# A change to a kernel

A Trainium2 kernel in raw Bass. Each change is traced through the code before it is run; then its result is given, and at the end why.

## The inputs

From the reference program:

~~~python
kernel_name = 'mk_audio_tower_d2_tok_audfeat768_r4_24239d'
~~~

The reference program's inputs, by name, type and shape:

~~~text
x: float32 [4, 64, 750]
L0_tok_w_t3: float32 [1, 4, 3]
L0_tok_b_t3: float32 [1]
L0_tok_w_c3: float32 [1, 4, 3]
L0_tok_b_c3: float32 [1]
L0_tok_w_t5: float32 [1, 4, 5]
L0_tok_b_t5: float32 [1]
L0_tok_w_c5: float32 [1, 4, 5]
L0_tok_b_c5: float32 [1]
L0_tok_w_t7: float32 [1, 4, 7]
L0_tok_b_t7: float32 [1]
L0_tok_w_c7: float32 [1, 4, 7]
L0_tok_b_c7: float32 [1]
L0_attn_Wq: float32 [192, 192]
L0_attn_Wk: float32 [192, 192]
L0_attn_Wv: float32 [192, 192]
L0_attn_Wo: float32 [192, 192]
L0_ffn_norm_w: float32 [192]
L0_ffn_router_w: float32 [8, 192]
L0_ffn_gate_w: float32 [8, 384, 192]
L0_ffn_up_w: float32 [8, 384, 192]
L0_ffn_down_w: float32 [8, 192, 384]
L1_attn_wq: float32 [192, 768]
L1_attn_wk: float32 [192, 768]
L1_attn_wv: float32 [192, 768]
L1_attn_wproj: float32 [768, 192]
L1_attn_bproj: float32 [192]
L1_attn_rk_v: float32 [30, 64]
L1_attn_rk_h: float32 [30, 64]
L1_attn_rv_v: float32 [30, 64]
L1_attn_rv_h: float32 [30, 64]
L1_ffn_Ws: float32 [192, 8]
L1_ffn_bs: float32 [8]
L1_ffn_W1: float32 [8, 192, 768]
L1_ffn_b1: float32 [8, 768]
L1_ffn_W2: float32 [8, 768, 192]
L1_ffn_b2: float32 [8, 192]
~~~

## The kernel

This version passes the check below. Parts that the changes do not touch are left out, as marked.

~~~python
import itertools
import numpy as np
import concourse.bass as bass
from concourse import mybir
from contextlib import ExitStack
F32 = mybir.dt.float32
F32R = mybir.dt.float32r
I32 = mybir.dt.int32
U32 = mybir.dt.uint32
ALU = mybir.AluOpType
ACT = mybir.ActivationFunctionType
AX = mybir.AxisListType
B, D, L = 4, 64, 750
KS = (3, 5, 7)
E = len(KS) * D
# ... lines 16 to 72 left out
        self.eng, self.sem, self.n = eng, sem, 0
# ... lines 74 to 88 left out
NE, SLOT = 8, 128
BEHIND = 5
BELOW = 23424
def token_mixer_and_attention(nc, keep, A, h, ident, W4, st, w1, wr, row):
    ctx = ExitStack()
    with ctx:
        def sb(name, shape, dt=F32):
            return ctx.enter_context(nc.sbuf_tensor(name, shape, dt))
        def sem(name):
            return keep.enter_context(nc.semaphore(name))
# ... lines 99 to 172 left out
        s_w1, s_wh = [sem(f"s_w1_{e}") for e in range(NE)], sem("s_wh")
# ... lines 174 to 211 left out
        def _(pool):
# ... lines 213 to 239 left out
            for j in range(3):
                pool.wait_ge(s_w4hi, j + 1)
                pool.tensor_tensor(w4[:, j, 1, :], raw[:, j, 0, :], w4[:, j, 0, :].bitcast(F32), ALU.subtract
                                   ).then_inc(s_w4lo, 1)
                pool.wait_ge(s_w4lo, 2 * j + 1)
                pool.tensor_tensor(w4[0:64, j, 3, :], raw[0:64, j, 1, :], w4[0:64, j, 2, :].bitcast(F32), ALU.subtract
# ... lines 246 to 398 left out
        def _(act):
# ... lines 400 to 433 left out
            def round_weights(e):
# ... lines 435 to 437 left out
                nc.scalar.activation(w1[0:64, e, 2, :], w1[0:64, e, 3, :].bitcast(F32), ACT.Copy).then_inc(s_wh, 1)
# ... lines 439 to 483 left out
        def _(dve):
# ... lines 485 to 488 left out
            def rest_of_weights(e, part):
                dve.wait_ge(s_wh, (e - BEHIND) % NE + 1)
                if part == 0:
                    v.tensor_tensor(w1[:, e, 1, :], w1[:, e, 1, :].bitcast(F32), w1[:, e, 0, :].bitcast(F32),
                                    ALU.subtract)
                else:
                    v.tensor_tensor(w1[0:64, e, 3, :], w1[0:64, e, 3, :].bitcast(F32), w1[0:64, e, 2, :].bitcast(F32),
                                    ALU.subtract)
# ... lines 497 to 532 left out
            link(v.tensor_tensor(rtc[:, 0, :], rtc[:, 0, :], bm[0:D, 0, :], ALU.subtract))
# ... lines 534 to 554 left out
            link(v.tensor_tensor(ag, hg, mg.unsqueeze(2).broadcast_to([P, NT, 3]), ALU.subtract))
# ... lines 556 to 584 left out
            rest_of_weights(5, 0)
# ... lines 586 to 594 left out
            rest_of_weights(5, 1)
            for b in range(B):
# ... lines 597 to 605 left out
                rest_of_weights(one, 0)
                rest_of_weights(one, 1)
                if two is not None:
                    rest_of_weights(two, 0)
# ... lines 610 to 614 left out
                if two is not None:
                    rest_of_weights(two, 1)
# ... lines 617 to 626 left out
                    dve.wait_ge(s_yt, t - 1)
                link(v.reciprocal(rden[:, t % 2, :], ps[t % 2][0:P, E:E + H0]))
                v.tensor_tensor(yn[:, t % 2, :].rearrange("p (h e) -> p h e", e=FEAT),
                                ps[t % 2][0:P, 0:E].rearrange("p (h e) -> p h e", e=FEAT),
                                rden[:, t % 2, :].unsqueeze(2).broadcast_to([P, H0, FEAT]), ALU.mult).then_inc(s_yn, 1)
                if t >= 2:
                    residual(t - 2)
                if t >= 4:
                    statistics(t - 4)
            residual(NT - 2)
            residual(NT - 1)
            for t in range(NT - 4, NT):
                statistics(t)
            dve.wait_ge(s_one, NT)
SLOT_BITS = SLOT.bit_length() - 1
# ... lines 642 to 648 stand in the diff
FIRST = ((0, 0), (0, 1), (1, 0), (2, 2), (2, 3))
ROUNDED_FIRST = ((0, 0), (1, 0), (2, 2), (0, 1), (2, 3))
BHI, BLO = 64, 65
NTOK = NT * P
ROW_PARTS = (slice(0, 112), slice(112, P))
class Moe:
    def __init__(self, name, top, width, gated):
        self.name, self.top, self.width, self.gated = name, top, width, gated
        self.tiles = (NT * P * top - NE) // SLOT + NE
        self.turns = (self.tiles - 2) // RING
        self.rest = self.tiles - RING * self.turns
        assert 2 <= self.rest
        self.cols = 2 * width if gated else width
        self.kc = width // 128
        self.wide = E if gated else 2 * E
# ... lines 664 to 670 left out
def moe(nc, keep, A, h, ident, cfg, out, st=None, w1=None, wr=None, row=None, room=None, share=None, Y=None,
# ... lines 672 to 674 left out
    with ctx:
        def sb(n, shape, dt=F32):
            return ctx.enter_context(nc.sbuf_tensor(f"{name}_{n}", shape, dt))
        def sem(n):
            return keep.enter_context(nc.semaphore(f"{name}_{n}"))
# ... lines 680 to 737 left out
        part = None if cfg.gated else sb("part", [P, PARTS, NT], BF16)
        prob = None if cfg.gated else sb("prob", [128, S])
        tile0 = None if cfg.gated else sb("tile0", [P, top, NT, S], BF16)
        with ExitStack() as first:
            xnT = first.enter_context(nc.sbuf_tensor(f"{name}_xnT", [96, 2 * GROUP, 2, P], F32))
            lgT = first.enter_context(nc.sbuf_tensor(f"{name}_lgT", [128, NT // GROUP, P], F32))
            bias_hi, bias_lo = (None if cfg.gated else first.enter_context(
                nc.sbuf_tensor(f"{name}_bias_{x}", [NE, cfg.cols], F32R)) for x in ("hi", "lo"))
        with ExitStack() as early:
            def table(n, shape, dt):
                return early.enter_context(nc.sbuf_tensor(f"{name}_{n}", shape, dt))
# ... lines 749 to 753 left out
        with ExitStack() as early:
            tileP = None if cfg.gated else early.enter_context(
                nc.sbuf_tensor(f"{name}_tileP", [P, NT, PARTS, S], BF16))
# ... lines 757 to 776 left out
        s_w1 = {} if cfg.gated else {e: sem(f"w1_{e}") for e in range(LOADED, NE)}
        s_wb, s_wh, s_wl, s_xo = (None if cfg.gated else sem(k) for k in ("wb", "wh", "wl", "xo"))
# ... lines 779 to 781 left out
        s_part, s_prob, s_b2, s_hr, s_wbr = (None if cfg.gated else sem(k) for k in ("part", "prob", "b2", "hr", "wbr"))
# ... lines 783 to 785 left out
        def _(sp):
            if not cfg.gated:
                sp.dma_start(wr[:], A[f"{name}_wr"]).then_inc(s_r, 16)
                sp.dma_start(row[:], A[f"{name}_row"].partition_broadcast(P)).then_inc(s_r, 16)
                sp.dma_start(bias_lo[:].bitcast(F32), A[f"{name}_b1"]).then_inc(s_wb, 16)
                for e in range(LOADED, NE):
# ... lines 792 to 807 left out
            if not cfg.gated:
                sp.wait_ge(s_wb, 18)
                for row_, part in ((BHI, bias_hi), (BLO, bias_lo)):
                    sp.dma_start(w1[row_:row_ + 1, :, 3, :].bitcast(F32), part[:].bitcast(F32)).then_inc(s_wbr, 16)
# ... lines 812 to 874 left out
                        pool.wait_ge(s_hr, RING * i + (j + 1))
                    n = RING * i + j
                    gather(j, take[:, n + RING:n + RING + 1])
                    pool.wait_ge(s_y, n + 2)
                    scatter(j, give[:, n:n + 1])
            for j in range(rest):
                n = RING * turns + j
                pool.wait_ge(s_y, n + 2)
                scatter(j, give[:, n:n + 1])
            for j in range(RING):
                pool.wait_ge(s_in[j], 16 * (turns + 1))
                pool.wait_ge(s_st[j], 16 * (turns + 1 + (j < rest)))
        @block.tensor
        def _(pe):
            def keep_running(n):
# ... lines 890 to 896 stand in the diff
                    if t >= GROUP:
                        pe.wait_ge(s_rc, t - GROUP + 1)
                    for k in range(2):
                        last = nc.tensor.transpose(psG[t % 2][0:96, t // 2 % 2, k * P:(k + 1) * P],
                                                   xn[:, t, 96 * k:96 * k + 96], ident[0:P, 0:P])
                    last.then_inc(s_rt, 1)
            def logits(g):
                pe.wait_ge(s_rc, GROUP * g + GROUP)
                if g == 0 and not cfg.gated:
                    pe.wait_ge(s_r, 32)
                if g >= 2:
                    pe.wait_ge(s_lc, g - 1)
                for k in range(2):
                    for z in range(GROUP):
                        last = nc.tensor.matmul((psY, psX)[g % 2][32 * z:32 * z + 32, 0:P], wr[:, k, :],
# ... lines 912 to 939 left out
                            keep_running(ahead_of["sums"])
                        pe.wait_ge(s_b, (k * NT + t) // LANES + 1)
                    if k == 0 and cfg.gated:
                        pe.wait_ge(s_wt, t + 1)
                    last = nc.tensor.matmul(psY[:, 0:2 * S], lane1[:, k, t, :],
                                            tile1[:, k, t, :, :].rearrange("p n s -> p (n s)"),
                                            start=(k == 0 and t == 0), stop=(k == top - 1 and t == NT - 1))
            last.then_inc(s_rank, 1)
            def to_columns(buf):
                nc.tensor.transpose(psX[:, 0:SLOT], xg[:, buf, 0:128], ident[:])
                last = nc.tensor.transpose(psX[0:64, SLOT:2 * SLOT], xg[:, buf, 128:E], ident[:])
                last.then_inc(s_xt, 1)
            def first_products(buf, e, order=FIRST):
                half = cfg.cols // 2
# ... lines 954 to 960 stand in the diff
                        last = nc.tensor.matmul(psG[buf][:, g, 0:half], tokens,
                                                w1[0:rows_, bass.ds(e, 1), k, g * half:(g + 1) * half].rearrange(
                                                    "d o f -> d (o f)"),
                                                start=(x == 0), stop=(x == len(FIRST) - 1))
                    last.then_inc(s_gu, 1)
            def probabilities():
                pe.wait_ge(s_part, 1)
                for t in range(NT):
                    last = nc.tensor.matmul(psY[:, 256:256 + PARTS * S], lane1[:, 0, t, :],
                                            tileP[:, t, :, :].rearrange("p n s -> p (n s)"),
                                            start=(t == 0), stop=(t == NT - 1))
                last.then_inc(s_prob, 1)
            for j in range(2):
                keep_running(ahead_of["second" if j else "gather"])
# ... lines 975 to 987 left out
            else:
                pe.wait_ge(s_wbr, 32)
                pe.wait_ge(s_wh, NE - LOADED)
# ... lines 991 to 1026 left out
        def _(act):
# ... lines 1028 to 1042 left out
            def round_weights(e):
# ... lines 1044 to 1046 left out
                nc.scalar.activation(w1[0:64, e, 2, :], w1[0:64, e, 3, :].bitcast(F32), ACT.Copy).then_inc(s_wh, 1)
# ... lines 1048 to 1067 left out
            if not cfg.gated:
                act.wait_ge(s_wb, 16)
                nc.scalar.activation(bias_hi[:], bias_lo[:].bitcast(F32), ACT.Copy).then_inc(s_wb, 1)
# ... lines 1071 to 1073 left out
            if not cfg.gated:
                for e in range(LOADED, NE):
# ... lines 1076 to 1093 left out
                        act.wait_ge(s_h, RING * i + (j + 1))
                        nc.scalar.activation(act_g[:], psG[j % 2][:, 0, 0:384], ACT.Silu).then_inc(s_sg, 1)
                    else:
                        act.wait_ge(s_gu, 2 * RING * i + (2 * j + 2))
                        act.wait_ge(s_ht, RING * i + (j + 1))
                        nc.scalar.activation(hid[:].rearrange("p (a f) -> p a f", a=2), psG[j % 2][:, :, 0:384],
                                             ACT.Gelu).then_inc(s_h, 1)
                    if j < ahead:
                        act.wait_ge(s_xt, RING * i + (j + 3))
                        columns(j % 2)
            for i in range(turns):
                turn(i, RING, RING)
            turn(turns, rest, rest - 2)
        @block.vector
        def _(dve):
# ... lines 1109 to 1115 stand in the diff
                                       w1[0:64, e, 2, :].bitcast(F32), ALU.mult, ALU.subtract).then_inc(s_wl, 1)
            def rest_of_tokens(i, j):
                dve.wait_ge(s_xh, RING * i + (j + 1))
                v.tensor_tensor(xT[:, j % 2, 1, :], psX[:, 0:SLOT], xT[:, j % 2, 0, :].bitcast(F32), ALU.subtract)
                v.tensor_tensor(xT[64:128, j % 2, 2, :], psX[0:64, SLOT:2 * SLOT],
                                xT[0:64, j % 2, 2, :].bitcast(F32), ALU.subtract).then_inc(s_xc, 1)
                if not cfg.gated:
                    v.tensor_copy(hres[:, j % RING, :], xg[:, j % RING, E:2 * E]).then_inc(s_hr, 1)
            def normalise(t):
                v.tensor_scalar(n[:, t, :], h[:, t, :], mv[:, t, 0:1], rstd[:, t:t + 1], ALU.subtract,
                                ALU.mult).then_inc(s_n, 1)
            if cfg.gated:
                for t in range(NT):
                    v.bn_aggr(mv[:, t, :], st[:, t, :]).then_inc(s_v, 1)
                link.n += NT
# ... lines 1131 to 1143 left out
                        dve.wait_ge(s_na, t // 2 + 1)
                    else:
                        dve.wait_ge(s_n, t // 2 + 1)
                    v.scalar_tensor_tensor(xn[:, t, :], n[:, t, :], msq[:, t:t + 1], row[:], ALU.mult,
                                           ALU.mult).then_inc(s_xn, 1)
                    if t % 2 == 0 and t + 3 < NT:
                        normalise(t + 3)
            else:
                def spread(b):
                    v.tensor_scalar(rstd[:, b * CH:(b + 1) * CH], mv[:, b * CH:(b + 1) * CH, 1], EPS, None, ALU.add
                                    ).then_inc(s_ln, 1)
                spread(B - 1)
                for b in range(B):
                    if b == B - 1:
                        dve.wait_ge(s_sd, 1)
# ... lines 1159 to 1164 stand in the diff
            for bank, lo, hi in ((psH[0:P, 0], 0, 4 * GROUP), (psY[0:P], 4 * GROUP, NT)):
                lps = bank[:, 0:32 * (hi - lo)].rearrange("p (t x) -> p t x", x=32)[:, :, 0:NE]
                if cfg.gated:
                    link(v.tensor_copy(lg[:, lo:hi, :], lps))
                else:
                    link(v.tensor_tensor(lg[:, lo:hi, :], lps, row[:].unsqueeze(1).broadcast_to([P, hi - lo, NE]),
                                         ALU.add))
            link(v.tensor_reduce(lm[:], lg[:], AX.X, ALU.max))
            v.tensor_tensor(lg[:], lg[:], lm[:].unsqueeze(2).broadcast_to([P, NT, NE]), ALU.subtract).then_inc(s_ls, 1)
            def divided():
                link(v.tensor_reduce(lm[:], lg[:], AX.X, ALU.add))
                link(v.reciprocal(lm[:], lm[:]))
                for k in range(top):
                    link(v.tensor_tensor(pe_[:, k, :], pe_[:, k, :], lm[:], ALU.mult))
            dve.wait_ge(s_ex, 1)
            pr = lg
            dve.wait_ge(s_z, 2)
            for k in range(top):
                link(v.tensor_reduce(pe_[:, k, :], pr[:], AX.X, ALU.max))
                link(v.tensor_tensor(tmp[:], pr[:], pe_[:, k, :].unsqueeze(2).broadcast_to([P, NT, NE]), ALU.is_equal))
                link(v.scalar_tensor_tensor(tmp[:].rearrange("p t e -> p (t e)"), tmp[:].rearrange("p t e -> p (t e)"),
                                            -float(NE), iotx[:].rearrange("p t e -> p (t e)"), ALU.mult, ALU.add))
                link(v.tensor_reduce(idx[:], tmp[:], AX.X, ALU.min))
                link(v.tensor_tensor(oh[:, k, :, :], tmp[:], idx[:].unsqueeze(2).broadcast_to([P, NT, NE]),
                                     ALU.is_equal))
                if k + 1 < top:
                    link(v.scalar_tensor_tensor(left[:].rearrange("p t e -> p (t e)"),
                                                oh[:, k, :, :].rearrange("p t e -> p (t e)"), -2.0,
                                                lg[:].rearrange("p t e -> p (t e)"), ALU.mult, ALU.add))
                    pr = left
            if top == 2:
# ... lines 1196 to 1202 stand in the diff
            link(v.tensor_tensor_scan(inc[:].rearrange(flat), ones[:], tot[:].rearrange(flat), 0.0, ALU.mult, ALU.add))
            link(v.tensor_tensor(exc[:], inc[:], tot[:], ALU.subtract))
            link(v.tensor_tensor(cnt[:], inc[:, :, NT - 1], exc[:, :, 0], ALU.subtract))
            link(v.tensor_tensor(big[:], cnt[:].unsqueeze(2).broadcast_to([128, NE, NT]),
                                 iot128[:].unsqueeze(1).broadcast_to([128, NE, NT]), ALU.is_gt))
            link(v.tensor_reduce(nt_[:], big[:], AX.X, ALU.add))
            link(v.tensor_tensor_scan(cum[:], ones[:, 0:NE], nt_[:], 0.0, ALU.mult, ALU.add))
            link(v.tensor_tensor(cnt[:], cum[:], nt_[:], ALU.subtract))
            link(v.scalar_tensor_tensor(cnt[:], cnt[:], float(SLOT), exc[:, :, 0], ALU.mult, ALU.subtract))
            link(v.tensor_tensor(exc[:], exc[:], cnt[:].unsqueeze(2).broadcast_to([128, NE, NT]), ALU.add))
            link(v.tensor_tensor(pos, exc[0:P].rearrange("p e t -> p t e"),
                                 psG[0][0:P, 0, 0:NT * NE].rearrange("p (t e) -> p t e", e=NE), ALU.add))
            for k in range(top):
                link(v.tensor_tensor(tmp[:], pos, oh[:, k], ALU.mult))
# ... lines 1217 to 1260 left out
            link(v.tensor_tensor(who[:, 1, :], who[:, 1, :], padrow[:], ALU.mult))
            link(v.tensor_tensor(who[:, 0, :], who[:, 0, :], who[:, 1, :], ALU.add))
            link(v.tensor_scalar(who[:, 0, :], who[:, 0, :], -1.0, None, ALU.add))
            v.tensor_copy(give[:], who[:, 0, :]).then_inc(s_pos, 1)
            def normal_added(b):
                at_ = slice(b * CH, (b + 1) * CH)
                v.tensor_tensor(h[:, at_, :], h[:, at_, :], n[:, at_, :], ALU.add)
            if cfg.gated:
                owners()
                normal_added(0)
                normal_added(1)
                rest_of_tokens(0, 0)
                normal_added(2)
                rest_of_tokens(0, 1)
# ... lines 1275 to 1284 stand in the diff
                        link(v.tensor_tensor(lm[:], pe_[:, 0, :] if x == 0 else lm[:], part[:, x, :], ALU.subtract))
                dve.wait_ge(s_wbr, 32)
                v.tensor_tensor(tileP[:], tile0[:, 0].unsqueeze(2).broadcast_to([P, NT, PARTS, S]),
# ... lines 1288 to 1294 stand in the diff
            v.sem_inc(s_h, 1)
            v.sem_inc(s_hc, 1)
            v.sem_inc(s_y, 1)
            def gated_hidden(i, j):
                dve.wait_ge(s_gu, 2 * RING * i + (2 * j + 2))
                dve.wait_ge(s_sg, RING * i + (j + 1))
                dve.wait_ge(s_ht, RING * i + (j + 1))
                v.tensor_tensor(hid[:], act_g[:], psG[j % 2][:, 1, 0:384], ALU.mult).then_inc(s_h, 1)
            def hidden_columns(i, j):
                dve.wait_ge(s_ht, RING * i + (j + 2))
                dve.wait_ge(s_c, RING * i + (j + 1))
                v.tensor_copy(hidT[:].rearrange("p (a f) -> p a f", a=nH), psH[:, :, 0:384]).then_inc(s_hc, 1)
            def turn(i, count, ahead):
                for j in range(count):
                    if j < ahead - (count < RING):
# ... lines 1310 to 1341 left out
def moe_inputs(f):
# ... lines 1343 to 1348 left out
    return {
# ... lines 1350 to 1355 left out
        "m1_w1": t(f["L1_ffn_W1"].transpose(1, 0, 2)),
# ... lines 1357 to 1361 left out
HG = 6
AHEAD = 8
QLO = 2
# ... lines 1365 to 1415 left out
    oh[NVG, 0] = oh[RH - 64 + GRID, 0] = 1
    oh[ONE - 64] = 1
    out["oh"] = oh
    ohv = oh.copy()
    ohv[ONE - 64] = 0
    ohv[DEN - 64] = 1
    out["ohT"] = np.ascontiguousarray(ohv.T.reshape(CH, P, 64).transpose(1, 0, 2))
    t = np.ascontiguousarray
    for k in "qkv":
        out["w" + k] = f["L1_attn_w" + k]
    out["wp"] = t(f["L1_attn_wproj"].reshape(NH // 2, 128, E).transpose(1, 0, 2))
    out["bp"] = f["L1_attn_bproj"]
    return {"a1_" + k: v for k, v in out.items()}
class Room:
# ... lines 1430 to 1440 stand in the diff
        turning = sb("turning", [128, GRID * NVG])
        vhi, vlo = sb("vhi", [P, CH, HG, 128], F32R), sb("vlo", [P, CH, HG, HD], F32R)
        hn = sb("hn", [128, 3, L + 2], F32R)
        with ExitStack() as early:
            by_column = early.enter_context(nc.sbuf_tensor("a1_by_column", [128, NPR, L], F32))
        PT = sb("PT", [P, 2, 2 * HP])
        Phi, Plo = sb("Phi", [P, 2, 2 * HP], F32R), sb("Plo", [P, 2, 2 * HP], F32R)
        nb = outs[0:P].rearrange("p a l -> p (a l)")[:, 0:CH * E].rearrange("p (c e) -> p c e", e=E)
        rdb = qhi[:].bitcast(F32)[:, 0:NPR, :]
        dcol = sb("dcol", [L // 10, HG, 10])
        oh = pairs[64:128, NPR - 1, 0:L]
        ohT = PT[:, 1, 0:CH * 64].rearrange("p (c d) -> p c d", d=64)
        st = PT[:, 0, 0:6 * NT].rearrange("p (t s) -> p t s", s=6)
        rstd = sb("rstd", [P, NT])
# ... lines 1455 to 1463 left out
                                                               for b in range(2)] + [[tokens(later[1], k) for k in range(2)]]
        self.all = (wq, wkv, wp, rqv, rqh, rv, bp, qhi, qlo, khi, klo, work, pairs, outs, turning, vhi, vlo, hn, PT, Phi, Plo, nb, rdb, dcol, oh, ohT, st, rstd, mv_, mean, nmx, mrow, by_column)
def window_attention(nc, keep, A, h, ident, W4, room, share, Y0, s_back, mv1, rstd1, w11, X1):
    ctx = ExitStack()
    with ctx:
        def sem(n):
            return keep.enter_context(nc.semaphore(f"a1_{n}"))
        (wq, wkv, wp, rqv, rqh, rv, bp, qhi, qlo, khi, klo, work, pairs, outs, turning, vhi, vlo, hn, PT, Phi, Plo, nb, rdb, dcol, oh, ohT, st, rstd, mv_, mean, nmx, mrow, by_column) = room.all
        psS = [ctx.enter_context(nc.psum_tensor(f"a1_S{i}", [128, 2, 512], F32)) for i in range(2)]
        psM = ctx.enter_context(nc.psum_tensor("a1_M", [128, 2, 512], F32))
        psO = ctx.enter_context(nc.psum_tensor("a1_O", [128, 2, 512], F32))
        s_bpw, s_turning = sem("bpw"), sem("turning")
        s_bp = sem("bp")
        s_wkv, s_wq, s_wp = sem("wkv"), sem("wq"), sem("wp")
# ... lines 1478 to 1484 stand in the diff
            "columns_rounded": 3,
            "columns_ready": 3,
            "k_product": 12,
            "khi_ready": 12,
            "klo_ready": 12,
            "q_product": 12,
            "pairs_ready": 12,
            "work_ready": 12,
            "v_product": 12,
            "vhi_ready": 12,
            "vlo_ready": 12,
            "table_product": 2 * NTS,
            "table_rows_act": 2 * NTS,
            "table_rows_dve": 2 * NTS,
# ... lines 1499 to 1505 left out
            "scores_ready": 72,
# ... lines 1507 to 1526 left out
        def waiter(eng, i):
            def wait(name, k):
                eng.wait_ge(sg[name], i * PER[name] + k)
            return wait
# ... lines 1531 to 1534 left out
        def _(sp):
# ... lines 1536 to 1552 left out
            def turn(i, last_batch):
                wait = waiter(sp, i)
                for half in range(2):
                    def max_row(u):
                        wait("max_row", u + 1)
                        sp.dma_start(qhi[ONE:ONE + 1, u % HG, :].bitcast(F32),
# ... lines 1559 to 1566 left out
                        sp.dma_start(rdens[two, 0:1].rearrange("h s -> s h"), dcol[L // 10 - 1:L // 10, two, 9],
                                     allow_slow_non_contiguous=True).then_inc(s_dw, 16)
                        sp.wait_ge(s_dw, (2 * i + half) * (32 * NPR) + 32 * (pr + 1))
                        for par in range(2):
                            sp.dma_start(rdb[64 * par:64 * par + 64, pr, 0:L],
                                         rdens[2 * pr + par, 0:L].partition_broadcast(64)).then_inc(s_db, 16)
                    u0 = half * HG
                    max_row(u0)
                    max_row(u0 + 1)
                    wait("row_scores", u0 * CH + AHEAD)
                    if not (half and last_batch):
                        load_keys_and_queries(1 - half)
                    sp.dma_start(wp[:], A["a1_wp"][:, half * NPR:(half + 1) * NPR]).then_inc(s_wp, 16)
                    if half and last_batch:
                        wait("k_product", 12)
# ... lines 1582 to 1588 stand in the diff
                        if u + 2 < u0 + HG:
                            max_row(u + 2)
                        wait("out_dve", u + 1)
                        sp.dma_start(dens[u % HG:u % HG + 1, 0:HP], work[DEN:DEN + 1, u % HG, 0:HP]).then_inc(s_dr, 16)
                        wait("out_act", u + 1)
                        sp.dma_start(dens[u % HG:u % HG + 1, HP:L], work[DEN:DEN + 1, u % HG, HP:L]
                                     ).then_inc(s_dr, 16)
                        if u % 2:
                            inverse(u % HG // 2)
                        if half and last_batch and u - u0 < B - 1:
                            waiter(sp, B - 2)("h_updated", 12)
                            b = u - u0
                            for ps in ROW_PARTS:
                                sp.dma_start(X1[b * L:(b + 1) * L, E:2 * E].rearrange("(c p) e -> p c e", p=P)[ps],
                                             h[ps, b * CH:(b + 1) * CH, :]).then_inc(s_next, 16)
                    if half == 0:
                        load_values(i, 1)
                    elif not last_batch:
# ... lines 1607 to 1613 left out
        def _(pool):
            for u in range(HG):
                pool.memset(klo[64:128, u].bitcast(F32), 0.0)
            for u in range(QLO):
                pool.memset(qlo[64:128, u].bitcast(F32), 0.0)
# ... lines 1619 to 1625 left out
            def queries_rest(i, half):
                wait = waiter(pool, i)
                for u in range(half * HG, half * HG + HG):
                    wait("qhi_ready", u + 1)
                    if u % HG >= QLO:
                        wait("scores_ready", (u - QLO + 1) * CH)
                    pool.tensor_tensor(qlo[0:ONE, u % HG % QLO, :], work[0:ONE, u % HG, 0:L],
                                       qhi[0:ONE, u % HG, :].bitcast(F32), ALU.subtract
# ... lines 1634 to 1651 left out
                    pool.sem_inc(s_turning, 1)
                    pool.tensor_copy(to[:, pr, :, 0:GRID], rows[:, pr, 0:FULL, :])
                    pool.tensor_copy(to[:, pr, :, GRID:NVG], last_row[:, pr])
                    last = pool.tensor_copy(by_column[:, pr, full:L - 1].rearrange("p (b a) -> p b a", a=GRID),
                                            rows[:, pr, FULL:GRID, :])
                last.then_inc(sg["pairs_turned"], 1)
            for i in range(B - 1):
                queries_rest(i, 0)
                turn_pairs(i, 0)
                divide(i, 0)
                queries_rest(i, 1)
                turn_pairs(i, 1)
                divide(i, 1)
            queries_rest(B - 1, 0)
# ... lines 1666 to 1671 stand in the diff
            if turned:
                lo = NVG * min(g, FULL) + (NVG - 1) * max(g - FULL, 0)
                return by_column[:, :, lo:lo + n]
            return pairs[:, :, g:g + GRID * (n - 1) + 1:GRID]
        def group_tokens(view, side, g, n):
            lo = g * (GRID if side == "v" else NVG)
            return view[:, :, lo:lo + n]
        def grid_rows(view, first, gs, n):
            lo = first + GRID * gs[0]
            return view[:, :, lo:lo + n * len(gs)].rearrange("p h (g n) -> p h g n", n=n)
        def grid_columns(view, first, gs, n):
            return view[:, :, first:first + GRID * n].rearrange("p h (n g) -> p h n g", g=GRID)[
                :, :, :, gs[0]:gs[0] + len(gs)]
        def relative_rows(eng, wait, half, par, copy, done):
            for m, (side, runs) in enumerate(TABLE_SETS):
# ... lines 1687 to 1702 left out
        def _(pe):
# ... lines 1704 to 1742 left out
            def fill(i, half, x, last_batch):
# ... lines 1744 to 1748 left out
                elif not last_batch:
# ... lines 1750 to 1840 left out
            def row_scores(wait, u, c, bank):
                for a in range(2):
                    last = nc.tensor.matmul(bank[0:P, a, 0:376], qhi[0:ONE, u % HG, c * P:(c + 1) * P],
                                            khi[0:ONE, u % HG, a * 374:a * 374 + 376], start=True, stop=True)
# ... lines 1845 to 1917 left out
            def words(i, half, last_batch):
                wait = waiter(pe, i)
                u0 = half * HG
                def scores(u, c):
# ... lines 1922 to 1928 left out
                    q1, q2 = qhi[:, u % HG, :], qlo[:, u % HG % QLO, :]
                    for x, (kk, qq) in enumerate(((khi, q1), (khi, q2), (klo, q1))):
# ... lines 1931 to 1933 left out
                    last.then_inc(sg["scores_ready"], 1)
# ... lines 1935 to 1956 left out
                for x in range(HG * CH):
                    if x > first:
                        fill(i, half, x, last_batch)
# ... lines 1960 to 1968 left out
                    elif x == first:
                        wait("max_row", u0 + HG)
                        fill(i, half, x, last_batch)
# ... lines 1972 to 1976 left out
            def turn(i, last_batch):
                words(i, 0, last_batch)
# ... lines 1979 to 1983 left out
                words(i, 1, last_batch)
                if last_batch:
# ... lines 1986 to 2012 left out
            pe.wait_ge(s_w, 16 * 3)
            pe.wait_ge(s_oz, 1)
            query_tables(None, 0, 0, False, 12)
            boundary(None, (0, 0))
            pe.wait_ge(s_og, 1)
            for i in range(B - 1):
                turn(i, False)
            turn(B - 1, True)
        @block.scalar
        def _(act):
            act.wait_ge(s_ln, 1)
            nc.scalar.activation(rstd[:, 0:CH], rstd[:, 0:CH], ACT.Sqrt).then_inc(s_sd, 1)
            act.wait_ge(s_oh, 32)
            for hh in range(HG):
# ... lines 2027 to 2034 stand in the diff
            def copy_tokens(i, g):
                wait = waiter(act, i)
                wait("tokens_turned", g + 1)
                at = slice(2 * g * P, 2 * (g + 1) * P)
                if g == 0:
                    nc.scalar.activation(hn[:, 0, L:L + 1], psM[:, 0, 0:1], ACT.Copy)
                    nc.scalar.activation(hn[0:64, 2, L:L + 1], psM[0:64, 0, 2 * P:2 * P + 1], ACT.Copy)
                nc.scalar.activation(hn[:, 0, at], psM[:, g % 2, 0:2 * P], ACT.Copy)
                nc.scalar.activation(hn[0:64, 2, at], psM[0:64, g % 2, 2 * P:4 * P], ACT.Copy
                                     ).then_inc(sg["columns_rounded"], 1)
            def keys_part(i, half, n):
                waiter(act, i)("k_product", half * 6 + n + 1)
                pr, a = n // 2, n % 2
                for par in range(2):
                    last = nc.scalar.activation(khi[0:64, 2 * pr + par, a * HALF:(a + 1) * HALF],
# ... lines 2050 to 2060 left out
            def fill(i, half, x, last_batch):
# ... lines 2062 to 2066 left out
                elif not last_batch:
# ... lines 2068 to 2085 left out
            def boundary(old, new):
# ... lines 2087 to 2102 left out
                for x in range(HG):
                    nc.scalar.activation(qhi[0:ONE, x, :], work[0:ONE, x, 0:L], ACT.Copy
# ... lines 2105 to 2117 left out
            def words(i, half, last_batch):
# ... lines 2119 to 2135 left out
                def turn_sums(u, part):
                    by_column = turning[RH:128, :].rearrange("p (b a) -> p b a", a=NVG)
                    by_row = work[RH:128, u % HG, 0:GRID * GRID].rearrange("p (a b) -> p b a", b=GRID)
                    if part == 0:
                        wait("out_dve", u + 1)
                        wait("out_act", u + 1)
                        if u > u0:
                            wait("sums_back", half * (HG - 1) + u - u0)
                        nc.scalar.activation(by_column[:, 0:14, 0:GRID], by_row[:, 0:14, :], ACT.Copy)
                        return
                    nc.scalar.activation(by_column[:, 14:GRID, 0:GRID], by_row[:, 14:GRID, :], ACT.Copy)
                    nc.scalar.activation(by_column[:, 0:FULL + 1, GRID], work[RH:128, u % HG, GRID * GRID:L], ACT.Copy
                                         ).then_inc(sg["sums_turned"], 1)
                for x in range(HG * CH):
                    u, c = divmod(u0 * CH + x, CH)
# ... lines 2151 to 2157 stand in the diff
                        wait("values_added", wd - 1)
                    for to in (Phi, PT):
                        last = nc.scalar.activation(to[:, wd % 2, :].rearrange("p (a l) -> p a l", a=2),
                                                    psS[wd % 2][0:P, :, 0:HP], ACT.Exp, scale=SCALE)
                    last.then_inc(sg["exp_ready"], 1)
                    if c == 0 and u > u0:
                        output(u - 1)
                    if c in (2, 3) and u > u0:
                        turn_sums(u - 1, c - 2)
                fill(i, half, HG * CH - 1, last_batch)
                output(u0 + HG - 1)
            def turn(i, last_batch):
                words(i, 0, last_batch)
                keys_part(i, 1, 4)
                keys_part(i, 1, 5)
                value_tables(i, 0)
                boundary((i, 0), (i, 1))
                words(i, 1, last_batch)
                if last_batch:
                    act.wait_ge(s_ln, 3)
                    value_tables(i, 1)
# ... lines 2179 to 2184 stand in the diff
                    queries_part(i + 1, 0, 3)
                    keys_part(i + 1, 0, 4)
                    keys_part(i + 1, 0, 5)
                    value_tables(i, 1)
                    boundary((i, 1), (i + 1, 0))
            copy_tokens(0, 0)
            copy_tokens(0, 1)
            copy_tokens(0, 2)
            for n in range(4):
                keys_part(0, 0, n)
            for n in range(6):
                queries_part(0, 0, n)
                if n:
                    work_rows(0, 0, n - 1)
# ... lines 2199 to 2206 left out
        def _(dve):
# ... lines 2208 to 2240 left out
            def normalise(i, c):
                t = i * CH + c
                v.tensor_scalar(nb[:, c, :], h[:, bass.ds(t, 1), :].rearrange("p o e -> p (o e)"),
                                mean[:, bass.ds(t, 1)], rstd[:, bass.ds(t, 1)], ALU.subtract,
                                ALU.mult).then_inc(sg["tokens_normal"], 1)
            def split_tokens(i, g):
                waiter(dve, i)("columns_rounded", g + 1)
                at = slice(2 * g * P, 2 * (g + 1) * P)
                if g == 0:
                    v.tensor_tensor(hn[:, 1, L:L + 1], psM[:, 0, 0:1], hn[:, 0, L:L + 1].bitcast(F32), ALU.subtract)
                    v.tensor_tensor(hn[64:128, 2, L:L + 1], psM[0:64, 0, 2 * P:2 * P + 1],
                                    hn[0:64, 2, L:L + 1].bitcast(F32), ALU.subtract)
                v.tensor_tensor(hn[:, 1, at], psM[:, g % 2, 0:2 * P], hn[:, 0, at].bitcast(F32), ALU.subtract)
                v.tensor_tensor(hn[64:128, 2, at], psM[0:64, g % 2, 2 * P:4 * P], hn[0:64, 2, at].bitcast(F32),
                                ALU.subtract).then_inc(sg["columns_ready"], 1)
# ... lines 2256 to 2259 left out
            def keys_part(i, half, n):
                waiter(dve, i)("khi_ready", half * 6 + n + 1)
                pr, a = n // 2, n % 2
                for par in range(2):
                    to = slice(a * HALF, (a + 1) * HALF)
                    last = v.tensor_tensor(klo[0:64, 2 * pr + par, to], psM[64 * par:64 * par + 64, a, a:a + HALF],
                                           khi[0:64, 2 * pr + par, to].bitcast(F32), ALU.subtract)
                last.then_inc(sg["klo_ready"], 1)
            def fill(i, half, x, last_batch):
# ... lines 2269 to 2271 left out
                elif not last_batch:
# ... lines 2273 to 2283 left out
            def next_rests(x):
                dve.wait_ge(s_w11h, 3 * (x + 1))
                for src, hi in ((w11[:, x, 1, :], w11[:, x, 0, :]), (w11[0:64, x, 3, :], w11[0:64, x, 2, :])):
                    v.scalar_tensor_tensor(src, src.bitcast(F32), 1.0, hi.bitcast(F32), ALU.mult, ALU.subtract)
# ... lines 2288 to 2317 left out
            def boundary(old, new):
                def values_rest(c):
# ... lines 2320 to 2323 left out
                    v.tensor_tensor(vlo[:, c, :, :],
                                    (psO, psS[1])[c > 1][0:P, c % 2, 0:HG * HD].rearrange("p (h d) -> p h d", d=HD),
                                    vhi[:, c, :, 0:64].bitcast(F32), ALU.subtract).then_inc(sg["vlo_ready"], 1)
# ... lines 2327 to 2409 left out
            def words(i, half, last_batch):
# ... lines 2411 to 2424 left out
                for x in range(HG * CH):
# ... lines 2426 to 2432 left out
                    if x > 0:
                        fill(i, half, x - 1, last_batch)
                    wait("exp_ready", wd + 1)
                    v.tensor_tensor(Plo[:, wd % 2, :], PT[:, wd % 2, :], Phi[:, wd % 2, :].bitcast(F32),
                                    ALU.subtract).then_inc(sg["exp_rest"], 1)
# ... lines 2438 to 2445 left out
                    if half == 1 and not last_batch:
                        if 16 <= x < 16 + CH:
                            normalise(i + 1, x - 16)
                    if half == 1 and last_batch:
# ... lines 2450 to 2453 left out
                fill(i, half, HG * CH - 1, last_batch)
                output(u0 + HG - 1)
            def turn(i, last_batch):
                words(i, 0, last_batch)
# ... lines 2458 to 2461 left out
                words(i, 1, last_batch)
                if last_batch:
# ... lines 2464 to 2512 left out
def build(nc, A, out):
    ctx = ExitStack()
    with ctx:
# ... lines 2516 to 2521 left out
        with ExitStack() as ahead:
            w11 = ahead.enter_context(nc.sbuf_tensor("m1_w1_ahead", [128, NE, 4, MOE1.cols], F32R))
        with ExitStack() as early:
# ... lines 2525 to 2541 left out
            window_attention(nc, third, A, h, ident, W4, room, share, Y0, s_back, mv1, rstd1, w11, X1)
        second.close()
        last = Stage(None)
        moe(nc, last, A, h, ident, MOE1, out, w1=w11, mv=mv1, rstd=rstd1, X=X1)
# ... lines 2546 to 2551 left out
    arrays, A = {}, {}
# ... lines 2553 to 2555 left out
        A[name] = nc.dram_tensor(f"in_{name}", a.shape, mybir.dt.from_np(a.dtype), kind="ExternalInput").ap()
# ... lines 2557 to 2560 left out
~~~

## The check

Each version is built for the chip and then run in the instruction-level simulator with its race detector on. The run must end, and the outputs must be finite and agree with the reference within bounds. A version can fail by a data race, a semaphore race, a deadlock, NaN or inf, wrong values, a read of memory that it has not written, or a refusal by the build. The simulator fills memory that was never written with NaN and refuses most reads of bytes that still belong to an earlier tile.

## Change 1, to the kernel above

~~~diff
--- before.py
+++ after.py
@@ -642,7 +642,8 @@
 BF16 = mybir.dt.bfloat16
 RING = 4
 GROUP = 4
-LOADED = 2
+LOADED = 5
+IN_WORDS = 2
 WEIGHTS_AT = 14
 LANES = 12
 PARTS = 3
@@ -890,7 +891,7 @@
                 for _ in range(n):
                     nc.tensor.matmul(spare[:, 0:128], ident[:], ident[:], start=True, stop=True)
             ahead_of = dict(zip(("tiles", "rank", "list", "sums", "gather", "second", "shares", "rests"),
-                                (16, 26, 60, 3, 28, 12, 0, 0) if cfg.gated else (6, 18, 44, 3, 26, 3, 2, 38)))
+                                (16, 26, 60, 3, 28, 12, 0, 0) if cfg.gated else (6, 18, 44, 3, 26, 3, 4, 20)))
             def turn_tiles(g):
                 for t in range(GROUP * g, GROUP * g + GROUP):
                     pe.wait_ge(s_xn if cfg.gated else s_n, t + 1)
@@ -954,7 +955,7 @@
                 for g in range(2):
                     for x, (m, k) in enumerate(order):
                         if order is ROUNDED_FIRST and k == 1 and g == 0:
-                            pe.wait_ge(s_wl, NE - LOADED)
+                            pe.wait_ge(s_wl, NE - IN_WORDS)
                         tokens, rows_ = xT[:, buf, m, :], 128
                         if k == 3 and not cfg.gated:
                             tokens, rows_ = xB[0:BLO + 1, buf, :], BLO + 1
@@ -1109,7 +1110,8 @@
             v = nc.vector
             link = Chain(dve, s_v)
             def rest_of_weights(e):
-                dve.wait_ge(s_wh, e - LOADED + 1)
+                if e >= LOADED:
+                    dve.wait_ge(s_wh, e - LOADED + 1)
                 v.scalar_tensor_tensor(w1[:, e, 1, :], w1[:, e, 1, :].bitcast(F32), 1.0, w1[:, e, 0, :].bitcast(F32),
                                        ALU.mult, ALU.subtract)
                 v.scalar_tensor_tensor(w1[0:64, e, 3, :], w1[0:64, e, 3, :].bitcast(F32), 1.0,
@@ -1159,6 +1161,8 @@
                         link(v.reciprocal(rstd[:, b * CH:(b + 1) * CH], rstd[:, b * CH:(b + 1) * CH]))
                     for t in range(b * CH, (b + 1) * CH):
                         normalise(t)
+                for e in range(IN_WORDS, LOADED):
+                    rest_of_weights(e)
             dve.wait_ge(s_lg, NT // GROUP)
             if not cfg.gated:
                 dve.wait_ge(s_r, 32)
@@ -1196,7 +1200,9 @@
                 v.tensor_tensor(msk[:], oh[:, 0], oh[:, 1], ALU.add).then_inc(s_m, 1)
             else:
                 v.tensor_copy(msk[:], oh[:, 0]).then_inc(s_m, 1)
-                divided()
+                dve.wait_ge(s_wb, 17)
+                v.tensor_tensor(bias_lo[:], bias_lo[:].bitcast(F32), bias_hi[:].bitcast(F32), ALU.subtract
+                                ).then_inc(s_wb, 1)
             dve.wait_ge(s_rank, 1)
             flat = "p e t -> p (e t)"
             link(v.tensor_copy(tot[:], psG[0][:, 1, 0:NT * NE].rearrange("p (t e) -> p e t", e=NE)))
@@ -1275,10 +1281,8 @@
                 divided()
                 normal_added(3)
             else:
-                dve.wait_ge(s_wb, 17)
-                v.tensor_tensor(bias_lo[:], bias_lo[:].bitcast(F32), bias_hi[:].bitcast(F32), ALU.subtract
-                                ).then_inc(s_wb, 1)
                 owners()
+                divided()
                 for x in range(PARTS):
                     link(v.tensor_copy(part[:, x, :], pe_[:, 0, :] if x == 0 else lm[:]))
                     if x + 1 < PARTS:
@@ -1288,7 +1292,7 @@
                                 part[:].rearrange("p x t -> p t x").unsqueeze(3).broadcast_to([P, NT, PARTS, S]),
                                 ALU.mult).then_inc(s_part, 1)
                 for e in range(LOADED, NE):
-                    if e == NE - 4:
+                    if e == NE - 2:
                         rest_of_tokens(0, 0)
                     rest_of_weights(e)
                 rest_of_tokens(0, 1)
@@ -1430,11 +1434,12 @@
     def __init__(self, nc, sb):
         wq, wkv = sb("wq", [128, 4, HG * HD], F32R), sb("wkv", [128, 4, HG * HD], F32R)
         rqv, rqh = sb("rqv", [128, NVG + 1, 64]), sb("rqh", [128, GRID + 1, 64])
+        qlo = sb("qlo", [128, QLO, L], F32R)
+        khi, klo = sb("khi", [128, HG, L], F32R), sb("klo", [128, HG, L], F32R)
         wp = sb("wp", [128, NPR, E])
         rv = sb("rv", [128, NVG + 1, 64])
         bp = sb("bp", [P, E])
-        qhi, qlo = sb("qhi", [128, HG, L], F32R), sb("qlo", [128, QLO, L], F32R)
-        khi, klo = sb("khi", [128, HG, L], F32R), sb("klo", [128, HG, L], F32R)
+        qhi = sb("qhi", [128, HG, L], F32R)
         work = sb("work", [128, HG, LW])
         pairs = sb("pairs", [128, NPR, L])
         outs = sb("outs", [128, NPR, LW])
@@ -1478,7 +1483,7 @@
         s_w, s_oh, s_oz, s_og = sem("w"), sem("oh"), sem("oz"), sem("og")
         s_v, s_ln, s_sd = sem("v"), sem("ln"), sem("sd")
         s_sum, s_sum3 = sem("sum"), sem("sum3")
-        s_next, s_w11, s_w11h = sem("next"), sem("w11"), sem("w11h")
+        s_next, s_w11, s_w11b, s_w11h = sem("next"), sem("w11"), sem("w11b"), sem("w11h")
         PER = {
             "tokens_normal": CH,
             "tokens_turned": 3,
@@ -1582,7 +1587,7 @@
                         wait("q_product", 12)
                         wait("v_product", 12)
                         wait("table_product", 2 * NTS)
-                        for e in range(LOADED):
+                        for e in range(IN_WORDS):
                             sp.dma_start(w11[:, e, 1, :].bitcast(F32), A["m1_w1"][0:128, e]).then_inc(s_w11, 16)
                             sp.dma_start(w11[0:64, e, 3, :].bitcast(F32), A["m1_w1"][128:E, e]).then_inc(s_w11, 16)
                     for u in range(u0, u0 + HG):
@@ -1666,6 +1671,10 @@
             turn_pairs(B - 1, 0)
             divide(B - 1, 0)
             queries_rest(B - 1, 1)
+            waiter(pool, B - 1)("scores_ready", 72)
+            for x in range(IN_WORDS, LOADED):
+                pool.dma_start(w11[:, x, 1, :].bitcast(F32), A["m1_w1"][0:128, x]).then_inc(s_w11b, 16)
+                pool.dma_start(w11[0:64, x, 3, :].bitcast(F32), A["m1_w1"][128:E, x]).then_inc(s_w11b, 16)
         def query_tokens(side, g, n, turned):
             if side == "v":
                 return pairs[:, :, GRID * g:GRID * g + n]
@@ -2027,8 +2036,10 @@
                 nc.scalar.activation(khi[64:128, hh, :], oh, ACT.Copy)
             def next_weights(n):
                 x, part = divmod(n, 3)
+                if n == 3 * IN_WORDS:
+                    act.wait_ge(s_w11b, 32 * (LOADED - IN_WORDS))
                 if n == 0:
-                    act.wait_ge(s_w11, 32 * LOADED)
+                    act.wait_ge(s_w11, 32 * IN_WORDS)
                 to, src = ((w11[:, x, 0, :], w11[:, x, 1, :]), (w11[64:128, x, 2, :], w11[0:64, x, 3, :]),
                            (w11[0:64, x, 2, :], w11[0:64, x, 3, :]))[part]
                 nc.scalar.activation(to, src.bitcast(F32), ACT.Copy).then_inc(s_w11h, 1)
@@ -2151,7 +2162,7 @@
                     wd = u * CH + c
                     if x > 0:
                         fill(i, half, x - 1, last_batch)
-                    if half == 1 and last_batch and WEIGHTS_AT <= x < WEIGHTS_AT + 3 * LOADED:
+                    if half == 1 and last_batch and WEIGHTS_AT <= x < WEIGHTS_AT + 3 * IN_WORDS:
                         next_weights(x - WEIGHTS_AT)
                     wait("scores_ready", wd + 1)
                     if wd >= u0 * CH + 2:
@@ -2179,6 +2190,8 @@
                     done = slice(0, (B - 1) * CH)
                     nc.scalar.activation(rstd1[:, done], rstd1[:, done], ACT.Sqrt).then_inc(s_sd, 1)
                     act.wait_ge(s_next, 16 * len(ROW_PARTS) * (B - 1))
+                    for n in range(3 * IN_WORDS, 3 * LOADED):
+                        next_weights(n)
                 else:
                     queries_part(i + 1, 0, 1)
                     queries_part(i + 1, 0, 2)
~~~

### Trace

1. Hunks, in order.
 - Constants: `LOADED` 2 to 5, new `IN_WORDS = 2`.
 - PE `ahead_of`: ungated filler counts "shares" 2 to 4, "rests" 38 to 20.
 - `first_products`: the `s_wl` threshold is `NE - IN_WORDS`.
 - `rest_of_weights`: waits on `s_wh` only for `e >= LOADED`.
 - DVE, ungated, after normalisation: new rests for experts 2, 3, 4 in `w1`.
 - `divided()` leaves its place before `s_rank`; the bias subtraction (`bias_lo`, `bias_hi`, `s_wb`) takes it.
 - Around `owners()`: the bias block before it is gone and `divided()` is added after it.
 - `rest_of_tokens(0, 0)` at `e == NE - 2`.
 - `Room`: `qlo`, `khi`, `klo` move ahead of `wp`, `rv`, `bp`; `qhi` follows them.
 - New semaphore `s_w11b`.
 - SP attention loads experts 0 and 1 only.
 - Pool: six new DMAs into `w11` for experts 2 to 4, after `scores_ready` 72.
 - ACT: waits in `next_weights`, the in-words range, and nine calls after the last words.

2. Which bytes do the new loads cover? `w11` is `[128, NE, 4, MOE1.cols]`; the two 384-column halves give cols = 768, so one expert takes 4*768*4 = 12288 bytes. Experts 2 to 4 cover offsets 24576 to 61440. In `Room`, `wq` and `wkv` take 6144 each. With GRID 27 and NVG 28 (28*20 + 27*7 = 749 = L-1), `rqv` takes 29*64*4 = 7424 and `rqh` 28*64*4 = 7168, ending at 26880. Then `qlo` takes 6000 (32880), `khi` 18000 (50880) and `klo` 18000 (68880), apart from small padding. If `Room` starts at `w11`'s base, as the old two-expert overlay (24576 inside 26880) suggests, the new loads hit `qlo`, then `khi` and part of `klo`. They stop before `wp`, `rv`, `bp`, `qhi`. The base line itself is left out.

3. Are all users of those bytes finished? Pool runs `waiter(pool, B - 1)("scores_ready", 72)`. One turn has 2 halves of HG*CH = 36 words, so 72 is the final score of the final batch. `scores` reads `(khi, q1), (khi, q2), (klo, q1)` and increments on its last matmul. The Trainium skill says matmuls start and complete in program order, so earlier reads, including `row_scores` and the query tables on `rqh`, are over. Writers of `khi` (ACT), `klo` (DVE) and `qlo` (Pool) precede the scores through their ready semaphores. DVE's read of `khi` in `keys_part` finishes with `klo_ready`. Pool's `queries_rest` reads `work` and `qhi`, outside the range. The final value tables and output work on values, `rv` and `PT`/`Phi`/`Plo`, above 61440. Closed by the wait at 72.

4. Could the reordering move something under a live buffer elsewhere? The moved group keeps its total: `work`, `pairs` and later tensors stay at their offsets, up to padding. `s_w`, `s_wp` and `s_bpw` belong to `window_attention`, so loads that signal them are issued there. `rdb` and the `ONE` row follow `qhi` by name. The lines that place the earlier stage against `Room` are left out; no printed line shows a conflict.

5. Do the new DMAs complete before ACT reads them? x = 2, 3, 4 with two DMAs each of 16 gives 96; ACT at n = 6 waits `32 * (LOADED - IN_WORDS)` = 96, the full total. Experts 0 and 1 give 64 on `s_w11` and ACT waits `32 * IN_WORDS` = 64. A partial total cannot satisfy either wait. The Pool queue does a plain F32 copy on both sides, `[128, 768]` and `[64, 768]`, legal for the software generator. The separate semaphore keeps the two queues' increments from mixing.

6. Rounding trips. In words x = 14 to 19, n = 0 to 5: experts 0 and 1. After the last words, n = 6 to 14: n = 6 is `divmod` (2, 0), n = 14 is (4, 2). Each third part copies `w11[0:64, x, 3]` to `w11[0:64, x, 2]`, and the middle part copies it to partitions 64 to 127, the passing operand form. `next_rests(x)` waits `3*(x+1)`; for experts 0 and 1 that is 3 and 6, still met in words. Its call sites are left out. The remaining nine increments start only after 6, so they cannot substitute for earlier ones.

7. Can ACT's wait on 96 hang? Pool reaches its DMAs after `queries_rest(B - 1, 1)` and score 72. ACT gets to n = 6 only after `words(i, 1, True)`, by which time all scores have been consumed. Pool needs nothing later from ACT. No cycle.

8. Expert 2 to 4 rests in `moe`: who orders ACT's rounding before DVE's `w1[:, e, 0, :]` read, now that `s_wh` is skipped? The rounding is in the previous stage, and DVE reads in the next one. Experts 0 and 1 and `mv1`, `rstd1` cross the same boundary. The stage-end lines are left out, so the closure rests on the block boundary joining the engines. In place, `w1[:, e, 1] = lo*1.0 - hi` reads raw weights written by DMA; the operands share start partition 0.

9. Counts. `s_wl`: experts 2, 3, 4 early, 5, 6, 7 late, so 6 = `NE - IN_WORDS`. The first low-part matmul waits for all 6. `s_wh`: ACT rounds 5, 6, 7, giving 3, and PE waits `NE - LOADED` = 3. DVE for e = 5, 6, 7 waits 1, 2, 3. The dict `s_w1` has keys 5 to 7 and SP loads the same range.

10. Token rests: e = 5, then e = 6 takes `rest_of_tokens(0, 0)`, then 6, 7, then `(0, 1)`. It waits `s_xh` 1, produced after PE's `to_columns`, which precedes PE's wait on `s_wh`. ACT's lines around its rounding loop are partly left out. On the printed lines the token path does not need DVE's weights.

11. Bias moved earlier: `bias_lo` arrives by DMA (16), ACT writes `bias_hi` and makes 17, DVE waits 17, writes and makes 18, and SP waits 18. Could ACT reach its bias copy only after something DVE does later? The printed `Copy` waits just `s_wb` 16; DVE already passed `s_ex`. The ACT lines between are left out, so this stays unproved either way. Is the memory live? The stacks let `tileP` take freed space, but `dve.wait_ge(s_wbr, 32)` still precedes its write. Tables written before the old, later subtraction had to leave the biases intact, so reading them sooner is no worse.

12. `divided()` after `owners()`: it reads `lg`, `lm` and `pe_`. With top 1, `left` is never substituted, and the printed position arithmetic writes `tot`, `inc`, `cnt`, `big`, `nt_`, `cum`, `exc`, `pos`, `tmp`, `who` and `give`, none of them these. The gated path also reads them after `owners()`. Each operation is linked, so the same-engine reads of `lm` are waited for, as the Trainium skill requires. `part` is copied afterwards from the divided `pe_[:, 0, :]`: right order and values. The bias subtraction between `msk` and `tot` shares no operand with either.

13. The filler counts change only repetitions of a matmul into `spare`. The tuple still has eight entries.

14. Weighing: no printed step gives a failure. The riskiest new access is Pool's DMA over `khi`/`klo`/`qlo`, closed by `scores_ready` 72. Remaining doubts are the unprinted placement of `Room`, ACT's order before the bias copy, and aliasing of `lg`. The forecast is that the version passes; a data race from the overlay would be the next possibility.

Verdict before the run: it passes the check (chance of passing: 77 in 100).

### Result

The version passed the check.

## Why change 1 passed

A near version failed with a semaphore race:

~~~text
SemaphoreRace: Activation (I-20465) waits for semaphore $232 a1_w11b >= 32, which can be met by Pool (I-9714) (incremented it to 16), Pool (I-9715) (incremented it to 32) and also by Pool (I-9718) (incremented it to 80), Pool (I-9719) (incremented it to 96): on hardware the wait may pass after either.
~~~

From that version to this one:

~~~diff
--- before.py
+++ after.py
@@ -2037,6 +2037,6 @@
             def next_weights(n):
                 x, part = divmod(n, 3)
-                if x >= IN_WORDS and part == 0:
-                    act.wait_ge(s_w11b, 32 * (x - IN_WORDS + 1))
+                if n == 3 * IN_WORDS:
+                    act.wait_ge(s_w11b, 32 * (LOADED - IN_WORDS))
                 if n == 0:
                     act.wait_ge(s_w11, 32 * IN_WORDS)
~~~

The change puts six DMAs on the Pool queue, for experts 2 to 4, all incrementing `s_w11b` by 16. ACT must not round an expert before its bytes land. `if n == 3 * IN_WORDS:` makes ACT wait once, at n = 6, for `32 * (LOADED - IN_WORDS)` = 96. That is the whole total 6*16, so only all six completions together meet it.

The near version waited `32 * (x - IN_WORDS + 1)`, that is 32, 64 and 96, one per expert. Its message says that the wait for 32 can be met by I-9714 and I-9715 and also by I-9718 and I-9719. Nothing orders the six completions, so a count of 32 does not say that expert 2 has landed. The Trainium skill's DMA page states the same rule: the writes of DMAs through the same engine are not ordered, and with several in flight on one semaphore, early engine completions of a later one can fill the count. In the near version ACT could then round stale bytes on a chip (not run).

The other risk is memory: the new loads likely overlay part of `qlo`, `khi` and `klo`. `waiter(pool, B - 1)("scores_ready", 72)` holds them until the last score matmul of the last batch (2*36 = 72) is done.

The trace in hindsight. The forecast was right. Step 5 decided it: six increments of 16 give 96, ACT waits for 96, and "A partial total cannot satisfy either wait". Step 3 closed the overlay with the wait at 72. The byte sums of step 2, the counts of step 9 and the rounding trips of step 6 recount correctly. Steps 2, 4, 8 and 11 rested on left-out lines: the base of `Room`, the placement of the earlier stage, the block boundary and ACT's order before the bias copy. The pass shows no fault there in the simulator, but does not show which lines protect them. No second fault was named.

To carry over. When loads are added on one queue with one shared semaphore, check that each wait counts every increment that is ordered neither after the wait nor after the increments it counts, because otherwise the count does not identify which DMA landed.
